# A change to a kernel

A Trainium2 kernel in raw Bass. Each change is traced through the code before it is run; then its result is given, and at the end why.

## The inputs

From the reference program:

~~~python
kernel_name = 'mk_xattn_ffn_d2_seqx_r4_e7d21c'
~~~

The reference program's inputs, by name, type and shape:

~~~text
x: float32 [4, 1024, 256]
ctx_1024: float32 [4, 154, 256]
mask_Bx1x1xS2_ik0: int32 [4, 1, 1, 154]
L0_xattn_W: float32 [256, 512]
L0_xattn_b: float32 [256]
L0_ffn_Wg: float32 [8, 256]
L0_ffn_W1: float32 [8, 512, 256]
L0_ffn_W2: float32 [8, 256, 512]
L0_ffn_W3: float32 [8, 512, 256]
L1_xattn_W_out: float32 [256, 256]
L1_ffn_w_gate: float32 [768, 256]
L1_ffn_w_up: float32 [768, 256]
L1_ffn_w_down: float32 [256, 768]
~~~

## The kernel

This version passes the check below. Parts that the changes do not touch are left out, as marked.

~~~python
from contextlib import ExitStack
import numpy as np
import concourse.bass as bass
from concourse import mybir
F32 = mybir.dt.float32
F32R = mybir.dt.float32r
BF16 = mybir.dt.bfloat16
I32 = mybir.dt.int32
U32 = mybir.dt.uint32
I16 = mybir.dt.int16
U16 = mybir.dt.uint16
ALU = mybir.AluOpType
ACT = mybir.ActivationFunctionType
AX = mybir.AxisListType
P = 128
B, L, D = 4, 1024, 256
N = B * L
NT = N // P
BT = L // P
DC = D // P
S2 = 154
SR = S2 - P
E, CAP, H = 8, 512, 512
# ... lines 24 to 28 left out
HI = 768
HIC = HI // P
QB = 32
EPS = 1e-5
STEP = 4
# ... lines 34 to 43 left out
def constants():
# ... lines 45 to 58 left out
    bits = np.broadcast_to((1 << np.arange(30, -1, -1)).astype(np.int32), (P, 31)).copy()
# ... lines 60 to 63 left out
class Chain:
    def __init__(self, eng, sem):
        self.eng, self.sem, self.n = eng, sem, 0
    def step(self, ins):
        ins.then_inc(self.sem, 1)
        self.n += 1
    def wait(self):
        self.eng.wait_ge(self.sem, self.n)
    def link(self, ins):
        self.step(ins)
        self.wait()
def skewed(eng, n, ahead, behind):
    ahead(0, 0)
    with eng.Fori(0, n // 2 - 1, 1) as i:
        ahead(i * 2 + 1, 1)
        behind(i * 2, 0)
        ahead(i * 2 + 2, 0)
        behind(i * 2 + 1, 1)
    ahead(n - 1, 1)
    behind(n - 2, 0)
    behind(n - 1, 1)
def skewed2(eng, n, ahead, behind):
    ahead(0, 0)
    ahead(1, 1)
    with eng.Fori(0, n // 2 - 1, 1) as i:
        for k in range(2):
            ahead(i * 2 + 2 + k, k)
            behind(i * 2 + k, k)
    behind(n - 2, 0)
    behind(n - 1, 1)
def chained(eng, n, body):
    with eng.Fori(0, n // 2 - 1, 1) as i:
        body(i * 2, 0, True)
# ... lines 97 to 102 stand in the diff
        body(i * 2 + 1, 1)
def norm_variance(dve, ch, stats, mean, var, tmp):
    ch.link(dve.tensor_tensor(mean, stats[:, :, 1], stats[:, :, 4], ALU.add))
    ch.step(dve.tensor_scalar(mean, mean, 0.5, None, ALU.mult))
    ch.step(dve.tensor_tensor(tmp, stats[:, :, 1], stats[:, :, 4], ALU.subtract))
    ch.link(dve.tensor_tensor(var, stats[:, :, 2], stats[:, :, 5], ALU.add))
    ch.step(dve.tensor_scalar(var, var, 1.0 / D, EPS, ALU.mult, ALU.add))
    ch.link(dve.tensor_tensor(tmp, tmp, tmp, ALU.mult))
    ch.link(dve.scalar_tensor_tensor(var, tmp, 0.25, var, ALU.mult, ALU.add))
def norm_rstd(dve, ch, root, var, rstd, tmp):
    ch.link(dve.reciprocal(rstd, root))
    ch.link(dve.tensor_tensor(tmp, rstd, rstd, ALU.mult))
    ch.link(dve.tensor_tensor(tmp, tmp, var, ALU.mult))
    ch.link(dve.tensor_scalar(tmp, tmp, -0.5, 1.5, ALU.mult, ALU.add))
    ch.link(dve.tensor_tensor(rstd, rstd, tmp, ALU.mult))
def build(nc, a, out):
    with ExitStack() as ctx:
        def sem(name):
            return ctx.enter_context(nc.semaphore(name))
        def sb(stack, name, shape, dt=F32):
            return stack.enter_context(nc.sbuf_tensor(name, shape, dt))
        bank = [ctx.enter_context(nc.psum_tensor(f"bank{i}", [P, 1024], F32)) for i in range(4)]
        x3_dram = nc.dram_tensor("x3_dram", (N, D), F32, kind="Internal").ap()
        x2_dram = nc.dram_tensor("x2_dram", (N, D), F32, kind="Internal").ap()
        row_dram = nc.dram_tensor("row_dram", (N, ROW), F32, kind="Internal").ap()
        def tiles(dram):
            return dram.rearrange("(t p) d -> p t d", p=P)
        def global_max(dve, ch, n, turned, at):
            ch.link(dve.tensor_reduce(amax[:], am[:, 0:n], AX.X, ALU.max))
            dve.wait_ge(turned, at + 1)
            ch.link(dve.tensor_reduce(am1[:], bank[3][0:1, 0:P], AX.X, ALU.max))
        def spread_max(pe, chain, turned, first):
            pe.wait_ge(chain, first)
            pe.transpose(bank[3][0:1, 0:P], amax[:], ident).then_inc(turned, 1)
            pe.wait_ge(chain, first + 1)
            pe.matmul(bank[3][:, 512:513], ones[0:1, :], am1[:], start=True, stop=True).then_inc(turned, 1)
# ... lines 139 to 141 left out
        x1 = sb(ctx, "x1", [P, NT, D])
# ... lines 143 to 149 left out
        wupT = sb(ctx, "wupT", [P, DC, HI])
        wgateT = sb(ctx, "wgateT", [P, DC, HI])
        wdownT = sb(ctx, "wdownT", [P, HIC, D])
        am = sb(ctx, "am", [P, 32])
        amax = sb(ctx, "amax", [P, 1])
        am1 = sb(ctx, "am1", [1, 1])
        qs = sb(ctx, "qs", [P, 12])
# ... lines 157 to 165 left out
        with ExitStack() as st:
# ... lines 167 to 171 left out
            x_in = [sem(f"x_in{b}") for b in range(B)]
            cst_in, ctx_in, wx_in = sem("cst_in"), sem("ctx_in"), sem("wx_in")
            a_dve, x_stat, x_root = sem("a_dve"), sem("x_stat"), sem("x_root")
            csum_done, csum_bc, bias_done, bias_bc = sem("csum_done"), sem("csum_bc"), sem("bias_done"), sem("bias_bc")
            with nc.Block() as block:
                @block.sync
                def _(sp):
                    sp.dma_start(cst[:], a["cst"]).then_inc(cst_in, 16)
                    for b in range(B):
                        sp.dma_start(xr[:, b * BT:(b + 1) * BT, :],
                                     tiles(a["x"])[:, b * BT:(b + 1) * BT, :]).then_inc(x_in[b], 16)
                @block.scalar
                def _(act):
                    act.dma_start(ctx_lo[:], a["ctx"][:, 0:P, :].rearrange("b s d -> s b d")).then_inc(ctx_in, 16)
                    act.dma_start(ctx_hi[:], a["ctx"][:, P:S2, :].rearrange("b s d -> s b d")).then_inc(ctx_in, 16)
                    act.dma_start(wx2T[:], a["wx2T"].rearrange("(c p) e -> p c e", p=P)).then_inc(wx_in, 16)
                    act.dma_start(b_bc[:], a["b"].rearrange("(o d) -> o d", o=1).broadcast_to([P, D])).then_inc(wx_in, 16)
                    act.dma_start(wx1T[:], a["wx1T"].rearrange("(c p) e -> p c e", p=P)).then_inc(wx_in, 16)
                    act.dma_start(wgT[:], a["wgT"].rearrange("(c p) e -> p c e", p=P)).then_inc(wx_in, 16)
                    act.wait_ge(x_stat, NT + 1)
                    act.activation(root[:], var[:], ACT.Sqrt).then_inc(x_root, 1)
                    act.wait_ge(wx_in, 64)
                @block.vector
                def _(dve):
# ... lines 196 to 206 left out
                    for b in range(B):
                        dve.tensor_tensor(bias[:, b, :], bank[1 + b // 2][:, (b % 2) * 512:(b % 2) * 512 + D], b_bc[:],
                                          ALU.add).then_inc(bias_bc, 1)
# ... lines 210 to 233 left out
        b_xn, b_t, b_xnT, b_mm, b_x1, b_st = (sem(n) for n in ("b_xn", "b_t", "b_xnT", "b_mm", "b_x1", "b_st"))
        b_dve, b_root, b_var, b_pre = sem("b_dve"), sem("b_root"), sem("b_var"), sem("b_pre")
        with nc.Block() as block:
            @block.vector
            def _(dve):
                ch = Chain(dve, b_dve)
                def normed(s, i):
                    dve.wait_ge(b_t, s + 1)
                    for k in range(STEP):
                        dve.tensor_scalar(xn[i][:, k, :], xr[:, s * STEP + k, :], mean[:, bass.ds(s * STEP + k, 1)],
                                          rstd[:, bass.ds(s * STEP + k, 1)], ALU.subtract, ALU.mult).then_inc(b_xn, 1)
                def added(s, i):
                    dve.wait_ge(b_mm, s + 1)
                    dve.wait_ge(b_pre, s + 1)
                    dve.tensor_tensor(x1[:, bass.ds(s * STEP, STEP), :], x1[:, bass.ds(s * STEP, STEP), :],
                                      bank[2 + i][:, :].rearrange("p (k d) -> p k d", k=STEP), ALU.add).then_inc(b_x1, 1)
                    dve.wait_ge(b_x1, s + 3)
                    for k in range(STEP):
                        dve.bn_stats(stats[:, s * STEP + k, :], x1[:, s * STEP + k, :]).then_inc(b_st, 1)
                dve.sem_inc(b_x1, 2)
# ... lines 254 to 260 left out
            def _(pe):
                pe.sem_inc(b_t, 2)
                def turned(s, i):
# ... lines 264 to 280 left out
            def _(act):
                act.sem_inc(b_xnT, 2)
                def copied(s, i):
                    act.wait_ge(b_t, s + 3)
                    act.copy(xnT[i][:].rearrange("p k c t -> p (k c t)"), bank[i][:, :]).then_inc(b_xnT, 1)
                act.preload_act_table(ACT.Sqrt)
                paired(act, NS, copied)
                act.wait_ge(b_var, 1)
                act.activation(root[:], var[:], ACT.Sqrt).then_inc(b_root, 1)
            @block.gpsimd
            def _(pool):
                for s in range(NS):
                    t = slice(s * STEP, (s + 1) * STEP)
                    b = s * STEP // BT
                    pool.tensor_tensor(x1[:, t, :], xr[:, t, :], bias[:, b:b + 1, :].broadcast_to([P, STEP, D]),
                                       ALU.add).then_inc(b_pre, 1)
        c_xn, c_t, c_xnT, c_mm, c_sc, c_x1 = (sem(n) for n in ("c_xn", "c_t", "c_xnT", "c_mm", "c_sc", "c_x1"))
        c_row = [sem(f"c_row{i}") for i in range(2)]
        with nc.Block() as block:
            @block.vector
            def _(dve):
                def normed(s, i):
                    dve.wait_ge(c_t, s + 1)
                    dve.wait_ge(c_row[i], s * 8 + (16 - 8 * i))
                    for k in range(STEP):
                        dve.tensor_scalar(xn[i][:, k, :], x1[:, s * STEP + k, :], mean[:, bass.ds(s * STEP + k, 1)],
                                          rstd[:, bass.ds(s * STEP + k, 1)], ALU.subtract, ALU.mult).then_inc(c_xn, 1)
# ... lines 308 to 311 left out
                dve.sem_inc(c_sc, 2)
                skewed2(dve, NS, normed, kept)
            @block.sync
            def _(sp):
                for i in range(2):
                    sp.sem_inc(c_row[i], 16)
                for b in range(B):
                    t = slice(b * BT, (b + 1) * BT)
                    sp.dma_start(tiles(x2_dram)[:, t, :], x1[:, t, :]).then_inc(c_x1, 16)
                def written(s, i):
                    sp.wait_ge(c_xn, s * STEP + STEP)
                    sp.dma_start(tiles(row_dram)[:, bass.ds(s * STEP, STEP), 0:D], xn[i][:]).then_inc(c_row[i], 16)
# ... lines 324 to 328 left out
            def _(pe):
                pe.sem_inc(c_t, 2)
                def turned(s, i):
# ... lines 332 to 348 left out
            def _(act):
                act.sem_inc(c_xnT, 2)
                def copied(s, i):
                    act.wait_ge(c_t, s + 3)
                    act.copy(xnT[i][:].rearrange("p k c t -> p (k c t)"), bank[i][:, :]).then_inc(c_xnT, 1)
                act.preload_act_table(ACT.Exp)
                paired(act, NS, copied)
        with ExitStack() as st:
            bits = sb(st, "bits", [P, 31], I32)
            byexp = sb(st, "byexp", [P, 2, E, SEG])
            sg = sb(st, "sg", [P, 2 * P])
# ... lines 360 to 373 left out
            wT = sb(st, "wT", [P, NT, E])
            idx32 = sb(st, "idx32", [32, E, 16], U32)
            sgn, cnt0, want, cnt, rowmax, negmax, star, need, sume, rsum = (small[:, i:i + 1] for i in range(10))
            d_dve, d_cnt, d_pe, d_act, d_bits, d_out = (sem(n) for n in ("d_dve", "d_cnt", "d_pe", "d_act", "d_bits", "d_out"))
            d_tot, d_wt, d_idx = sem("d_tot"), sem("d_wt"), sem("d_idx")
            NB = 31
            onesw = ones[:, 0:1].broadcast_to([P, 2 * P])
            with nc.Block() as block:
                @block.sync
                def _(sp):
                    sp.dma_start(bits[:], a["bits"]).then_inc(d_bits, 16)
                    sp.wait_ge(d_wt, 1)
                    sp.dma_start(tiles(row_dram)[:, :, D:ROW], wT[:]).then_inc(d_out, 16)
                    sp.wait_ge(d_idx, 1)
                    for g in range(CT):
                        sp.dma_start(idx[32 * g:32 * g + 32, :, :], idx32[:, :, CT * g:CT * g + CT]).then_inc(d_out, 16)
                    sp.wait_ge(d_out, 16 * (1 + CT))
# ... lines 391 to 468 left out
                def _(act):
                    act.wait_ge(d_dve, 12)
                    act.activation(v[:], sg[:], ACT.Exp, bias=negmax).then_inc(d_act, 1)
# ... lines 472 to 511 left out
        with ExitStack() as st:
# ... lines 513 to 521 left out
            gate = [sb(st, f"gate{i}", [P, CAP]) for i in range(2)]
# ... lines 523 to 530 left out
            with nc.Block() as block:
                @block.sync
                def _(sp):
                    def weights(e, i):
                        sp.wait_ge(e_y, e + 1)
                        sp.dma_start(w1[i][:], a["w1T"][bass.ds(e, 1)].rearrange("o (c p) h -> p (o c) h", p=P)).then_inc(e_w[i], 16)
                        sp.dma_start(w3[i][:], a["w3T"][bass.ds(e, 1)].rearrange("o (c p) h -> p (o c) h", p=P)).then_inc(e_w[i], 16)
                        sp.dma_start(w2[i][:], a["w2T"][bass.ds(e, 1)].rearrange("o (c p) d -> p (o c) d", p=P)).then_inc(e_w[i], 16)
                    paired(sp, E, weights)
# ... lines 540 to 592 left out
                def _(act):
                    act.sem_inc(e_xc, 1)
                    def copied(e, i):
                        act.wait_ge(e_xT, e + 3)
                        act.copy(xgT[i][:].rearrange("p c t -> p (c t)"), bank[0][:, :]).then_inc(e_xc, 1)
# ... lines 598 to 605 left out
                    at = 0
# ... lines 607 to 614 left out
                def _(pe):
                    pe.sem_inc(e_xT, 2)
                    pe.sem_inc(e_y, 2)
                    def turned(e, i):
# ... lines 619 to 646 left out
        with ExitStack() as st:
            f_in = [sem(f"f_in{b}") for b in range(B)]
            f_norm, f_st, f_root, f_var, f_cp, f_wt = (sem(n) for n in ("f_norm", "f_st", "f_root", "f_var", "f_cp", "f_wt"))
            with nc.Block() as block:
                @block.sync
                def _(sp):
                    for b in range(B):
                        t = slice(b * BT, (b + 1) * BT)
                        sp.dma_start(xr[:, t, :], tiles(x2_dram)[:, t, :]).then_inc(f_in[b], 16)
                @block.scalar
                def _(act):
                    for i, wT in enumerate((wupT, wgateT)):
                        for c in range(DC):
                            act.wait_ge(f_wt, i * DC + c + 1)
                            act.copy(wT[:, c, :], bank[i * DC + c][:, 0:HI]).then_inc(f_cp, 1)
                    for g in range(2):
                        act.wait_ge(f_wt, 2 * DC + g + 1)
                        act.copy(wdownT[:, g * 3:g * 3 + 3, :], bank[g][:, 0:3 * D].rearrange("p (c d) -> p c d", c=3)).then_inc(f_cp, 1)
                    act.wait_ge(f_var, 1)
                    act.activation(root[:], var[:], ACT.Sqrt).then_inc(f_root, 1)
# ... lines 667 to 679 left out
                def _(pe):
# ... lines 681 to 687 left out
                    for g in range(2):
                        for c in range(3):
                            for n in range(DC):
                                at = 2 * HIC * D + n * HI + (g * 3 + c) * P
# ... lines 692 to 694 left out
        with ExitStack() as st:
# ... lines 696 to 698 left out
            G, GH = 4, 4
            RR = GH * SR
# ... lines 701 to 741 left out
            ORDER = (0, 2, 1, 3)
# ... lines 743 to 746 left out
                def _(sp):
                    sp.dma_start(ctx_lo[:], a["ctx"][:, 0:P, :].rearrange("b s d -> s b d")).then_inc(g_in, 16)
                    sp.dma_start(ctx_hi[:], a["ctx"][:, P:S2, :].rearrange("b s d -> s b d")).then_inc(g_in, 16)
                    sp.dma_start(woT[:], a["woT"].rearrange("(c p) e -> p c e", p=P)).then_inc(g_in, 16)
                    sp.dma_start(tailones[:], a["tail"]).then_inc(g_in, 16)
                    sp.dma_start(mk_lo[:], a["maskT"][0:P, :]).then_inc(g_mk, 16)
                    sp.dma_start(mk_hi[:], a["maskT"][P:S2, :]).then_inc(g_mk, 16)
                    for h in range(GH):
                        sp.dma_start(mk_rr[h * SR:(h + 1) * SR, :], a["maskT"][P:S2, :]).then_inc(g_mk, 16)
                    sp.wait_ge(g_in, 64)
                @block.gpsimd
                def _(pool):
                    for t in (*K, *Kr, *Kb, *V, *Vr, *kx, *kxb, qx, qb, ones2):
                        pool.memset(t[:].bitcast(F32) if t.dtype == F32R else t[:], 0.0).then_inc(g_pool, 1)
# ... lines 761 to 783 left out
                def _(pe):
                    pe.wait_ge(g_dve, 3)
                    pe.matmul(TB[:, 0:B], ones, va_lo[:], start=True, stop=False)
                    pe.matmul(TB[:, 0:B], ones[0:SR, :], va_hi[:], start=False, stop=True).then_inc(g_any, 1)
# ... lines 788 to 797 left out
            with nc.Block() as block:
                @block.sync
                def _(sp):
                    def tails(b, i, at):
                        sp.wait_ge(g_done, b + 1)
                        for h in range(GH):
                            sp.dma_start(Vr[i][h * SR:(h + 1) * SR, :, h, :],
                                         a["ctx"][bass.ds(at, 1), P:S2, :].rearrange("o s (g h d) -> (o s) g h d", g=G, h=GH)[:, :, h, :]
                                         ).then_inc(g_vr[i], 16)
                    blocks(sp, lambda: tails(0, 0, 0), tails, lambda s, b, r, nx: None)
                    sp.wait_ge(g_vr[0], 16 * GH * 3)
                    sp.wait_ge(g_vr[1], 16 * GH * 2)
                @block.gpsimd
                def _(pool):
# ... lines 812 to 827 left out
                    def split(n):
                        pool.wait_ge(g_q, n * QT + QT)
                        pool.sem_inc(g_go, 1)
                        pool.tensor_copy(qx[:, :, :, 0:HD], q[:]).then_inc(g_qx, 1)
                        pool.tensor_copy(qx[:, :, :, 2 * HD:3 * HD], q[:]).then_inc(g_qx, 1)
                        pool.wait_ge(g_qx, n * 3 + 2)
                        pool.sem_inc(g_go, 1)
                        pool.tensor_tensor(qx[:, :, :, HD:2 * HD], q[:], qx[:, :, :, 0:HD].bitcast(F32), ALU.subtract).then_inc(g_qx, 1)
# ... lines 836 to 838 left out
                    def body(s, b, r, nx):
                        pool.wait_ge(g_tf, s * QT + QT)
                        split(s + 1)
                    blocks(pool, first, keys, body)
                @block.vector
                def _(dve):
# ... lines 845 to 859 left out
                    def queries(n, at):
                        dve.wait_ge(g_tb, n)
                        dve.wait_ge(g_qx, n * 3 + 1)
                        for dst, done in ((qb[:, :, :, 0:HD], g_qb), (q[:], g_q)):
                            for k in range(QT):
                                t = at * QT + k
                                dve.tensor_scalar(dst[:, k, :, :], xr[:, bass.ds(t, 1), :].rearrange("p o (h d) -> p (o h) d", d=HD),
                                                  mean[:, bass.ds(t, 1)], rstd[:, bass.ds(t, 1)], ALU.subtract, ALU.mult).then_inc(done, 1)
                    def maximum(n, m):
                        dve.wait_ge(g_mx, n * 16 + m + 1)
                        k, g = m // G, m % G
                        dve.tensor_reduce(qx[:, k, g * GH:(g + 1) * GH, MROW].rearrange("p (u h) -> p u h", u=2),
                                          (MX, TB)[m % 2][:].rearrange("p (u x) -> p u x", u=2)[:, :, 0:2 * S2].rearrange("p u (h s) -> p u h s", h=2),
                                          AX.X, ALU.max, negate=True).then_inc(g_red, 1)
                    def turned(n):
# ... lines 875 to 882 left out
                    def first():
                        dve.sem_inc(g_red, 2)
                        dve.sem_inc(g_n, 1)
                        dve.sem_inc(g_x3, 1)
                        dve.sem_inc(g_qx, 1)
                        for dst, done in ((qb[:, :, :, 0:HD], g_qb), (q[:], g_q)):
                            for k in range(QT):
                                dve.tensor_scalar(dst[:, k, :, :], xr[:, k, :].rearrange("p (h d) -> p h d", d=HD),
                                                  mean[:, k:k + 1], rstd[:, k:k + 1], ALU.subtract, ALU.mult).then_inc(done, 1)
# ... lines 892 to 895 left out
                    def body(s, b, r, nx):
# ... lines 897 to 908 left out
                        dve.tensor_tensor(x, x, OO[:].rearrange("p (k d) -> p k d", k=QT), ALU.add).then_inc(g_x3, 1)
# ... lines 910 to 914 left out
                def _(act):
                    act.preload_act_table(ACT.Exp)
                    def cast(n):
                        act.wait_ge(g_tb, n + 1)
                        act.copy(qTb[:].rearrange("p k g t -> p (k g t)"), TB[:].bitcast(BF16)).then_inc(g_qTb, 1)
                    def keys(b, i, at):
                        act.wait_ge(g_kt, b + 2)
                        act.wait_ge(g_done, b + 1)
                        for h in range(GH):
                            rows = slice(h * MW, (h + 1) * MW)
                            act.copy(Kb[i][rows, :, h, :], SP_[rows, 0:G * S2 // 2].bitcast(BF16).rearrange("p (g s) -> p g s", g=G)).then_inc(g_Kb, 1)
                    def outputs(s, h):
                        act.wait_ge(g_pv, s * units + (h + 1) * (units // 2) + 2)
                        act.wait_ge(g_n, s * 16 + h * 8 + 1)
                        act.copy(ob[h][:], OO[:]).then_inc(g_ob, 1)
                    def turned(n):
                        for f in range(QT - 1):
                            act.wait_ge(g_tf, n * QT + f + 1)
                            act.copy(qT[:, :, f, :], (MX, TB)[f % 2][:].rearrange("p (n t) -> p n t", n=PR)).then_inc(g_qTa, 1)
                    def first():
                        act.sem_inc(g_p, 2)
                        act.sem_inc(g_ob, 1)
# ... lines 937 to 939 left out
                    def body(s, b, r, nx):
                        if r == 0:
                            act.wait_ge(g_mc, s * 2 + 4)
                        for n in range(units):
# ... lines 944 to 946 left out
                            rows, at = (P, 0) if h < GH else (RR, 2)
                            act.activation(pr[n % 2][0:rows, :], SP_[0:rows, (n % 2) * half:(n % 2 + 1) * half], ACT.Exp,
                                           bias=mcol[b][0:rows, at + 1:at + 2], scale=mcol[b][0:rows, at:at + 1]).then_inc(g_p, 1)
# ... lines 950 to 957 left out
                def _(pe):
# ... lines 959 to 997 left out
                    def first():
                        pe.sem_inc(g_kt, 1)
                        pe.sem_inc(g_done, 2)
                        pe.sem_inc(g_pv, 2)
# ... lines 1002 to 1008 left out
                    def body(s, b, r, nx):
                        def score(n):
# ... lines 1011 to 1013 left out
                            if h < GH:
                                at = g * GH + ORDER[h]
# ... lines 1016 to 1022 left out
                        def values(n):
# ... lines 1024 to 1029 left out
                            if h < GH:
                                at = g * GH + ORDER[h]
                                rows = slice(at % 8 // 2 * 32, at % 8 // 2 * 32 + 32)
                                for o, w in enumerate((V[b][:, at // 2, at % 2, :], ones2[:, at % 2, :])):
                                    mm = pe.matmul(OO[rows, o * half:(o + 1) * half], w, pr[n % 2][:, :], start=(at % 2 == 0), stop=False,
                                                   skip_group_check=True)
                            else:
                                rows = slice(g % 2 * 64, g % 2 * 64 + 64)
                                for o, w in enumerate((Vr[b][:, g, :, :].rearrange("r h d -> r (h d)"), tailones[:])):
                                    mm = pe.matmul(OO[rows, o * half:(o + 1) * half], w, pr[n % 2][0:RR, :], start=False, stop=True,
                                                   skip_group_check=True)
# ... lines 1041 to 1065 left out
                        if r == 1:
                            pe.sem_inc(g_done, 1)
                    def next_keys(b, i, at):
                        pe.wait_ge(g_qTa, b * 6)
                        pe.wait_ge(g_qTd, b * 2)
                        keys(b, i, at)
                    blocks(pe, first, next_keys, body)
        QMAX = 32767.0
        MAGIC = 1.5 * 2.0 ** 23
        xqT = x1[:].rearrange("p t d -> p (t d)").rearrange("p (c t) -> p c t", c=DC)
        with ExitStack() as st:
            xn = sb(st, "hxn", [P, NT, D])
            xq = [sb(st, f"xq{i}", [P, STEP, D]) for i in range(2)]
            h_x3, h_dve, h_var, h_root, h_xn, h_am, h_pe, h_xq, h_t, h_xqT = (
                sem("h_" + n) for n in "x3 dve var root xn am pe xq t xqT".split())
            with nc.Block() as block:
                @block.sync
                def _(sp):
                    for b in range(B):
                        t = slice(b * BT, (b + 1) * BT)
                        sp.dma_start(tiles(x3_dram)[:, t, :], xr[:, t, :]).then_inc(h_x3, 16)
                    sp.wait_ge(h_x3, 16 * B)
                @block.vector
                def _(dve):
                    ch = Chain(dve, h_dve)
# ... lines 1091 to 1094 left out
                    def largest(s, i):
                        for k in range(STEP):
                            t = s * STEP + k
                            dve.tensor_scalar(xn[:, t, :], xr[:, t, :], mean[:, bass.ds(t, 1)], rstd[:, bass.ds(t, 1)],
                                              ALU.subtract, ALU.mult).then_inc(h_xn, 1)
                        dve.wait_ge(h_xn, s * STEP + STEP)
                        dve.tensor_reduce(am[:, bass.ds(s, 1)], xn[:, bass.ds(s * STEP, STEP), :], AX.XY, ALU.max,
                                          apply_absolute_value=True).then_inc(h_am, 1)
                    paired(dve, NS, largest)
                    dve.wait_ge(h_am, NS)
                    global_max(dve, ch, NS, h_pe, 0)
                    dve.wait_ge(h_pe, 2)
                    ch.link(dve.tensor_scalar(qs[:, 0:1], bank[3][:, 512:513], 1.0 / QMAX, 1e-12, ALU.mult, ALU.max))
                    ch.link(dve.reciprocal(qs[:, 1:2], qs[:, 0:1]))
                    def quantized(s, i):
                        dve.wait_ge(h_t, s + 1)
                        dve.tensor_scalar(xq[i][:], xn[:, bass.ds(s * STEP, STEP), :], qs[:, 1:2], MAGIC, ALU.mult, ALU.add).then_inc(h_xq, 1)
                    paired(dve, NS, quantized)
                @block.scalar
                def _(act):
                    act.preload_act_table(ACT.Sqrt)
                    act.wait_ge(h_var, 1)
                    act.activation(root[:], var[:], ACT.Sqrt).then_inc(h_root, 1)
                    act.sem_inc(h_xqT, 2)
                    def rounded(s, i):
                        act.wait_ge(h_t, s + 3)
                        act.activation(xqT[:, :, bass.ds(s * STEP * P, STEP * P)], bank[i][:].rearrange("p (c t) -> p c t", c=DC),
                                       ACT.Copy, bias=-MAGIC).then_inc(h_xqT, 1)
                    paired(act, NS, rounded)
                @block.tensor
                def _(pe):
                    spread_max(pe, h_dve, h_pe, 13)
                    pe.sem_inc(h_t, 2)
                    def turned(s, i):
                        pe.wait_ge(h_xq, s + 1)
                        pe.wait_ge(h_xqT, s + 1)
                        for k in range(STEP):
                            for c in range(DC):
                                mm = pe.transpose(bank[i][:, (c * STEP + k) * P:(c * STEP + k + 1) * P],
                                                  xq[i][:, k, c * P:(c + 1) * P], ident)
                        mm.then_inc(h_t, 1)
                    paired(pe, NS, turned)
        resid.close()
        TB_ = 512
        NB_ = N // TB_
        PAIRS = HIC // 2
        big = ctx.enter_context(ExitStack())
# ... lines 1142 to 1214 stand in the diff
                    ch.link(dve.tensor_scalar(qs[:, 10:11], qs[:, 4:5], 1.0 / 65536, None, ALU.mult))
                    ch.link(dve.tensor_tensor(qs[:, 11:12], bank[3][:, 512:513], qs[:, 10:11], ALU.mult))
# ... lines 1217 to 1233 stand in the diff
                    ch.link(dve.tensor_tensor(qs[:, 10:11], qs[:, 6:7], qs[:, 2:3], ALU.mult))
                    ch.link(dve.tensor_tensor(qs[:, 11:12], bank[3][:, 512:513], qs[:, 10:11], ALU.mult))
                    ch.link(dve.tensor_scalar(qs[:, 8:9], qs[:, 11:12], 1.0 / QMAX, 1e-12, ALU.mult, ALU.max))
                    ch.link(dve.reciprocal(qs[:, 11:12], qs[:, 8:9]))
                    ch.link(dve.tensor_tensor(qs[:, 9:10], qs[:, 11:12], qs[:, 10:11], ALU.mult))
# ... lines 1239 to 1260 stand in the diff
                @block.sync
# ... lines 1262 to 1271 stand in the diff
                    for i in range(2):
# ... lines 1273 to 1308 stand in the diff
           L1_xattn_W_out, L1_ffn_w_gate, L1_ffn_w_up, L1_ffn_w_down):
    import concourse.bacc as bacc
    from concourse.bass_utils import run_bass_kernel_spmd as run
    def turned(w):
        return np.ascontiguousarray(np.swapaxes(np.asarray(w), -1, -2))
    cst, bits = constants()
    arrays = {
        "x": np.ascontiguousarray(np.asarray(x).reshape(N, D)),
        "ctx": np.ascontiguousarray(ctx_1024),
        "maskT": turned(np.asarray(mask_Bx1x1xS2_ik0).reshape(B, S2)),
        "wx1T": turned(np.asarray(L0_xattn_W)[:, :D]), "wx2T": turned(np.asarray(L0_xattn_W)[:, D:]),
        "b": np.ascontiguousarray(L0_xattn_b), "wgT": turned(L0_ffn_Wg),
        "w1T": turned(L0_ffn_W1), "w2T": turned(L0_ffn_W2), "w3T": turned(L0_ffn_W3),
        "woT": turned(L1_xattn_W_out),
        "w_gate": np.ascontiguousarray(L1_ffn_w_gate), "w_up": np.ascontiguousarray(L1_ffn_w_up),
        "w_down": np.ascontiguousarray(L1_ffn_w_down),
        "cst": cst, "bits": bits, "tail": tail_ones(),
    }
    nc = bacc.Bacc("TRN2", target_bir_lowering=False, num_devices=1)
    aps = {k: nc.dram_tensor(f"in_{k}", v.shape, mybir.dt.from_np(v.dtype), kind="ExternalInput").ap()
           for k, v in arrays.items()}
    out = nc.dram_tensor("out", (N, D), F32, kind="ExternalOutput").ap()
# ... lines 1331 to 1333 left out
~~~

## The check

Each version is built for the chip and then run in the instruction-level simulator with its race detector on. The run must end, and the outputs must be finite and agree with the reference within bounds. A version can fail by a data race, a semaphore race, a deadlock, NaN or inf, wrong values, a read of memory that it has not written, or a refusal by the build. The simulator fills memory that was never written with NaN and refuses most reads of bytes that still belong to an earlier tile.

## Change 1, to the kernel above

~~~diff
--- before.py
+++ after.py
@@ -97,6 +97,20 @@
         body(i * 2 + 1, 1, True)
     body(n - 2, 0, True)
     body(n - 1, 1, False)
+def deep(eng, n, k, ahead, behind):
+    ahead(0, 0)
+    with eng.Fori(0, n // k - 1, 1) as i:
+        for j in range(k):
+            ahead(i * k + j + 1, (j + 1) % k)
+            behind(i * k + j, j)
+    for s in range(n - k, n):
+        if s + 1 < n:
+            ahead(s + 1, (s + 1) % k)
+        behind(s, s % k)
+def turns(eng, n, k, body):
+    with eng.Fori(0, n // k, 1) as i:
+        for j in range(k):
+            body(i * k + j, j)
 def paired(eng, n, body):
     with eng.Fori(0, n // 2, 1) as i:
         body(i * 2, 0)
@@ -1142,73 +1156,98 @@
         fb = sb(big, "fb", [P, HIC, N])
         upst = ctx.enter_context(ExitStack())
         upq = sb(upst, "upq", [P, HIC, N], I16)
-        for stage, wT in (("up", wupT), ("gate", wgateT)):
-            i_mm, i_f, i_am, i_dve, i_pe, i_q = (sem(f"{stage}_" + n) for n in "mm f am dve pe q".split())
-            with nc.Block() as block:
-                @block.tensor
-                def _(pe):
-                    pe.sem_inc(i_f, PAIRS)
-                    with pe.Fori(0, NB_, 1) as s:
-                        for j in range(PAIRS):
-                            pe.wait_ge(i_f, s * PAIRS + j + 1)
-                            for m in range(2):
-                                for c in range(DC):
-                                    mm = pe.matmul(bank[j][:, m * TB_:(m + 1) * TB_], wT[:, c, (j * 2 + m) * P:(j * 2 + m + 1) * P],
-                                                   xqT[:, c, bass.ds(s * TB_, TB_)], start=(c == 0), stop=(c == DC - 1))
-                            mm.then_inc(i_mm, 1)
-                    spread_max(pe, i_dve, i_pe, 1)
-                @block.scalar
-                def _(act):
-                    with act.Fori(0, NB_, 1) as s:
-                        for j in range(PAIRS):
-                            act.wait_ge(i_mm, s * PAIRS + j + 1)
-                            act.copy(fb[:, j * 2:j * 2 + 2, bass.ds(s * TB_, TB_)],
-                                     bank[j][:].rearrange("p (m t) -> p m t", m=2)).then_inc(i_f, 1)
-                @block.vector
-                def _(dve):
-                    ch = Chain(dve, i_dve)
-                    with dve.Fori(0, NB_, 1) as s:
-                        for j in range(PAIRS):
-                            dve.wait_ge(i_f, s * PAIRS + j + 1 + PAIRS)
-                            dve.tensor_reduce(am[:, bass.ds(s * PAIRS + j, 1)], fb[:, j * 2:j * 2 + 2, bass.ds(s * TB_, TB_)],
-                                              AX.XY, ALU.max, apply_absolute_value=True).then_inc(i_am, 1)
-                    dve.wait_ge(i_am, NB_ * PAIRS)
-                    global_max(dve, ch, NB_ * PAIRS, i_pe, 0)
-                    dve.wait_ge(i_pe, 2)
-                    at = 2 if stage == "up" else 4
+        NC = NB_ * PAIRS
+        u_mm, u_f, u_am, u_dve, u_pe, u_q = (sem("u_" + n) for n in "mm f am dve pe q".split())
+        with nc.Block() as block:
+            @block.tensor
+            def _(pe):
+                def products(wT, base, s):
+                    for j in range(PAIRS):
+                        pe.wait_ge(u_f, s * PAIRS + base + j + 1)
+                        for m in range(2):
+                            for c in range(DC):
+                                mm = pe.matmul(bank[j][:, m * TB_:(m + 1) * TB_], wT[:, c, (j * 2 + m) * P:(j * 2 + m + 1) * P],
+                                               xqT[:, c, bass.ds(s * TB_, TB_)], start=(c == 0), stop=(c == DC - 1))
+                        mm.then_inc(u_mm, 1)
+                pe.sem_inc(u_f, PAIRS)
+                with pe.Fori(0, NB_, 1) as s:
+                    products(wupT, 0, s)
+                products(wgateT, NC, 0)
+                spread_max(pe, u_dve, u_pe, 1)
+                with pe.Fori(1, NB_, 1) as s:
+                    products(wgateT, NC, s)
+                spread_max(pe, u_dve, u_pe, 1 + 1 + 4 + 1)
+            @block.scalar
+            def _(act):
+                def copied(base, s, j):
+                    act.wait_ge(u_mm, s * PAIRS + base + j + 1)
+                    act.copy(fb[:, j * 2:j * 2 + 2, bass.ds(s * TB_, TB_)],
+                             bank[j][:].rearrange("p (m t) -> p m t", m=2)).then_inc(u_f, 1)
+                with act.Fori(0, NB_, 1) as s:
+                    for j in range(PAIRS):
+                        copied(0, s, j)
+                with act.Fori(0, NB_, 1) as s:
+                    for j in range(PAIRS):
+                        act.wait_ge(u_q, s * PAIRS + j + 1)
+                        copied(NC, s, j)
+            @block.vector
+            def _(dve):
+                ch = Chain(dve, u_dve)
+                def largest(base, s, j):
+                    dve.wait_ge(u_f, s * PAIRS + base + j + 1 + PAIRS)
+                    dve.tensor_reduce(am[:, bass.ds(s * PAIRS + j, 1)], fb[:, j * 2:j * 2 + 2, bass.ds(s * TB_, TB_)],
+                                      AX.XY, ALU.max, apply_absolute_value=True).then_inc(u_am, 1)
+                def scaled(base, turned, at):
+                    dve.wait_ge(u_am, base + NC)
+                    global_max(dve, ch, NC, u_pe, turned)
+                    dve.wait_ge(u_pe, turned + 2)
                     ch.link(dve.tensor_tensor(qs[:, 10:11], bank[3][:, 512:513], qs[:, 0:1], ALU.mult))
                     ch.link(dve.tensor_scalar(qs[:, at:at + 1], qs[:, 10:11], 1.0 / QMAX, 1e-12, ALU.mult, ALU.max))
                     ch.link(dve.reciprocal(qs[:, 11:12], qs[:, at:at + 1]))
                     ch.link(dve.tensor_tensor(qs[:, at + 1:at + 2], qs[:, 11:12], qs[:, 0:1], ALU.mult))
-                    if stage == "up":
-                        for j in range(HIC):
-                            dve.tensor_scalar(upq[:, j, :], fb[:, j, :], qs[:, 3:4], None, ALU.mult).then_inc(i_q, 1)
+                with dve.Fori(0, NB_, 1) as s:
+                    for j in range(PAIRS):
+                        largest(0, s, j)
+                scaled(0, 0, 2)
+                with dve.Fori(0, NB_, 1) as s:
+                    for j in range(PAIRS):
+                        dve.tensor_scalar(upq[:, j * 2:j * 2 + 2, bass.ds(s * TB_, TB_)], fb[:, j * 2:j * 2 + 2, bass.ds(s * TB_, TB_)],
+                                          qs[:, 3:4], None, ALU.mult).then_inc(u_q, 1)
+                        largest(NC, s, j)
+                scaled(NC, 2, 4)
         with ExitStack() as st:
+            W = 2 * TB_
             xtmp = x1[:].rearrange("p t d -> p (t d)")
-            gq = [xtmp[:, i * 1024:i * 1024 + 512].bitcast(I16) for i in range(2)]
-            sg = [xtmp[:, 2048 + i * 1024:2048 + (i + 1) * 1024] for i in range(2)]
-            sq = [xtmp[:, 4096 + i * 1024:4096 + i * 1024 + 512].bitcast(U16) for i in range(2)]
-            k_gq, k_sg, k_sq, k_g, k_am, k_dve, k_pe = (sem("k_" + n) for n in "gq sg sq g am dve pe".split())
-            NC = NB_ * PAIRS
+            NB4 = 4
+            gq = [xtmp[:, i * TB_:(i + 1) * TB_].bitcast(I16) for i in range(NB4)]
+            sq = [xtmp[:, (NB4 + i) * TB_:(NB4 + i + 1) * TB_].bitcast(U16) for i in range(NB4)]
+            sg = [xtmp[:, (NB4 + i) * W:(NB4 + i + 1) * W] for i in range(NB4)]
+            k_gq, k_sg, k_sq, k_g, k_am, k_dve, k_pe, k_go = (sem("k_" + n) for n in "gq sg sq g am dve pe go".split())
             fc = fb[:].rearrange("p c t -> p (c t)")
             uc = upq[:].rearrange("p c t -> p (c t)")
             with nc.Block() as block:
                 @block.vector
                 def _(dve):
                     ch = Chain(dve, k_dve)
-                    def integers(n, i):
+                    def rounded(n, i):
+                        dve.wait_ge(k_sg, n + 1)
                         dve.wait_ge(k_g, n + 1)
-                        dve.tensor_scalar(gq[i], fc[:, bass.ds(n * 1024, 1024)], qs[:, 5:6], None, ALU.mult).then_inc(k_gq, 1)
+                        dve.tensor_scalar(sq[i], sg[i], 65536.0, 65535.0, ALU.mult, ALU.min).then_inc(k_sq, 1)
+                    def largest(n, base):
+                        dve.wait_ge(k_g, n + base + NB4 + 1)
+                        dve.tensor_reduce(am[:, bass.ds(n, 1)], fc[:, bass.ds(n * W, W)], AX.X, ALU.max,
+                                          apply_absolute_value=True).then_inc(k_am, 1)
                     def gated(n, i):
-                        dve.wait_ge(k_sg, n + 1)
-                        dve.tensor_scalar(sq[i], sg[i], 65536.0, 65535.0, ALU.mult, ALU.min).then_inc(k_sq, 1)
-                        dve.wait_ge(k_sq, n + 1)
-                        dve.tensor_tensor(fc[:, bass.ds(n * 1024, 1024)], gq[i], sq[i], ALU.mult).then_inc(k_g, 1)
-                        dve.wait_ge(k_g, n + 3)
-                        dve.tensor_reduce(am[:, bass.ds(n, 1)], fc[:, bass.ds(n * 1024, 1024)], AX.X, ALU.max,
-                                          apply_absolute_value=True).then_inc(k_am, 1)
-                    dve.sem_inc(k_g, 2)
-                    skewed(dve, NC, integers, gated)
+                        dve.wait_ge(k_sq, n + NB4 + 1)
+                        dve.tensor_tensor(fc[:, bass.ds(n * W, W)], gq[i], sq[i], ALU.mult).then_inc(k_g, 1)
+                        largest(n, 0)
+                    def timed_up(n, i):
+                        dve.wait_ge(k_gq, n + NC + 1)
+                        dve.tensor_tensor(fc[:, bass.ds(n * W, W)], gq[i], uc[:, bass.ds(n * W, W)], ALU.mult).then_inc(k_g, 1)
+                        largest(n, NC)
+                    dve.sem_inc(k_g, NB4)
+                    dve.sem_inc(k_sq, NB4)
+                    deep(dve, NC, NB4, rounded, gated)
                     dve.wait_ge(k_am, NC)
                     global_max(dve, ch, NC, k_pe, 0)
                     dve.wait_ge(k_pe, 2)
@@ -1217,17 +1256,7 @@
                     ch.link(dve.tensor_scalar(qs[:, 6:7], qs[:, 11:12], 1.0 / QMAX, 1e-12, ALU.mult, ALU.max))
                     ch.link(dve.reciprocal(qs[:, 11:12], qs[:, 6:7]))
                     ch.link(dve.tensor_tensor(qs[:, 7:8], qs[:, 11:12], qs[:, 10:11], ALU.mult))
-                    def gate_integers(n, i):
-                        dve.wait_ge(k_g, NC + n + 1)
-                        dve.tensor_scalar(gq[i], fc[:, bass.ds(n * 1024, 1024)], qs[:, 7:8], None, ALU.mult).then_inc(k_gq, 1)
-                    def timed_up(n, i):
-                        dve.wait_ge(k_gq, NC + n + 1)
-                        dve.tensor_tensor(fc[:, bass.ds(n * 1024, 1024)], gq[i], uc[:, bass.ds(n * 1024, 1024)],
-                                          ALU.mult).then_inc(k_g, 1)
-                        dve.wait_ge(k_g, NC + n + 3)
-                        dve.tensor_reduce(am[:, bass.ds(n, 1)], fc[:, bass.ds(n * 1024, 1024)], AX.X, ALU.max,
-                                          apply_absolute_value=True).then_inc(k_am, 1)
-                    skewed(dve, NC, gate_integers, timed_up)
+                    turns(dve, NC, NB4, timed_up)
                     dve.wait_ge(k_am, 2 * NC)
                     global_max(dve, ch, NC, k_pe, 2)
                     dve.wait_ge(k_pe, 4)
@@ -1239,22 +1268,33 @@
                 @block.scalar
                 def _(act):
                     act.preload_act_table(ACT.Sigmoid)
+                    def integers(n, i, base, factor):
+                        act.wait_ge(k_g, n + base + 1)
+                        act.sem_inc(k_go, 1)
+                        act.activation(gq[i], fc[:, bass.ds(n * W, W)], ACT.Copy, scale=factor).then_inc(k_gq, 1)
                     def sigmoid(n, i):
+                        integers(n, i, 0, qs[:, 5:6])
                         act.wait_ge(k_gq, n + 1)
-                        act.wait_ge(k_g, n + 1)
+                        act.wait_ge(k_sq, n + 1)
                         act.activation(sg[i], gq[i], ACT.Sigmoid, scale=qs[:, 4:5]).then_inc(k_sg, 1)
-                    paired(act, NC, sigmoid)
+                    turns(act, NC, NB4, sigmoid)
+                    act.wait_ge(k_dve, 2 + 5)
+                    turns(act, NC, NB4, lambda n, i: integers(n, i, NC, qs[:, 7:8]))
                 @block.tensor
                 def _(pe):
                     spread_max(pe, k_dve, k_pe, 1)
                     spread_max(pe, k_dve, k_pe, 1 + 1 + 5 + 1)
         upst.close()
         with ExitStack() as st:
-            oi = [sb(st, f"oi{i}", [P, HIC, TB_], I16) for i in range(2)]
-            oq = [x1[:].rearrange("p t d -> p (t d)")[:, i * 3072:(i + 1) * 3072].rearrange("p (c t) -> p c t", c=HIC) for i in range(2)]
-            x3 = [sb(st, f"x3_{i}", [P, STEP, D]) for i in range(2)]
-            y = [sb(st, f"y{i}", [P, STEP, D]) for i in range(2)]
-            m_i, m_q, m_mm, m_y = (sem("m_" + n) for n in "i q mm y".split())
+            OW = HIC * TB_
+            xtmp = x1[:].rearrange("p t d -> p (t d)")
+            oi = [xtmp[:, i * OW // 2:(i + 1) * OW // 2].bitcast(I16).rearrange("p (c t) -> p c t", c=HIC) for i in range(2)]
+            x3, y = ([xtmp[:, OW + (2 * n + i) * STEP * D:OW + (2 * n + i + 1) * STEP * D].rearrange("p (k d) -> p k d", k=STEP)
+                      for i in range(2)] for n in range(2))
+            oh = [sb(st, f"oh{i}", [P, HIC, TB_], F32R) for i in range(2)]
+            ol = sb(st, "ol", [P, HIC, TB_], F32R)
+            wh, wl = sb(st, "wh", [P, HIC, D], F32R), sb(st, "wl", [P, HIC, D], F32R)
+            m_i, m_h, m_l, m_mm, m_y, m_w, m_go = (sem("m_" + n) for n in "i h l mm y w go".split())
             m_x = [sem(f"m_x{i}") for i in range(2)]
             m_out = [sem(f"m_out{i}") for i in range(2)]
             with nc.Block() as block:
@@ -1262,10 +1302,10 @@
                 def _(sp):
                     def loaded(s, i):
                         sp.wait_ge(m_y, s + 1)
-                        sp.dma_start(x3[i][:], tiles(x3_dram)[:, bass.ds(s * STEP, STEP), :]).then_inc(m_x[i], 16)
+                        sp.dma_start(x3[i], tiles(x3_dram)[:, bass.ds(s * STEP, STEP), :]).then_inc(m_x[i], 16)
                     def stored(s, i):
                         sp.wait_ge(m_y, s + 3)
-                        sp.dma_start(tiles(out)[:, bass.ds(s * STEP, STEP), :], y[i][:]).then_inc(m_out[i], 16)
+                        sp.dma_start(tiles(out)[:, bass.ds(s * STEP, STEP), :], y[i]).then_inc(m_out[i], 16)
                     for i in range(2):
                         sp.sem_inc(m_out[i], 16)
                     skewed(sp, NB_, loaded, stored)
@@ -1273,36 +1313,49 @@
                         sp.wait_ge(m_out[i], 16 + 16 * (NB_ // 2))
                 @block.vector
                 def _(dve):
-                    def integers(s, i):
-                        dve.wait_ge(m_q, s + 1)
-                        dve.tensor_scalar(oi[i][:], fb[:, :, bass.ds(s * TB_, TB_)], qs[:, 9:10], None, ALU.mult).then_inc(m_i, 1)
+                    def remainders(s, i):
+                        dve.wait_ge(m_h, s + 1)
+                        dve.wait_ge(m_mm, s + 2)
+                        dve.tensor_tensor(ol[:], oi[i], oh[i][:].bitcast(F32), ALU.subtract).then_inc(m_l, 1)
                     def added(s, i):
                         dve.wait_ge(m_mm, s + 3)
                         dve.wait_ge(m_x[i], s * 8 + (16 - 8 * i))
                         dve.wait_ge(m_out[i], s * 8 + (16 - 8 * i))
-                        dve.scalar_tensor_tensor(y[i][:].rearrange("p k d -> p (k d)"), bank[i][:], qs[:, 8:9],
-                                                 x3[i][:].rearrange("p k d -> p (k d)"), ALU.mult, ALU.add).then_inc(m_y, 1)
+                        dve.scalar_tensor_tensor(y[i].rearrange("p k d -> p (k d)"), bank[i][:], qs[:, 8:9],
+                                                 x3[i].rearrange("p k d -> p (k d)"), ALU.mult, ALU.add).then_inc(m_y, 1)
+                    dve.tensor_copy(wh[:], wdownT[:]).then_inc(m_w, 1)
+                    dve.wait_ge(m_w, 1)
+                    dve.tensor_tensor(wl[:], wdownT[:], wh[:].bitcast(F32), ALU.subtract).then_inc(m_w, 1)
                     dve.sem_inc(m_y, 2)
-                    skewed(dve, NB_, integers, added)
+                    dve.sem_inc(m_l, 2)
+                    skewed(dve, NB_, remainders, added)
                 @block.scalar
                 def _(act):
-                    act.sem_inc(m_q, 2)
-                    def widened(s, i):
+                    def integers(s, i):
+                        act.wait_ge(m_l, s + 1)
+                        act.sem_inc(m_go, 1)
+                        act.activation(oi[i], fb[:, :, bass.ds(s * TB_, TB_)], ACT.Copy, scale=qs[:, 9:10]).then_inc(m_i, 1)
                         act.wait_ge(m_i, s + 1)
                         act.wait_ge(m_mm, s + 1)
-                        act.copy(oq[i], oi[i][:]).then_inc(m_q, 1)
-                    paired(act, NB_, widened)
+                        act.copy(oh[i][:], oi[i]).then_inc(m_h, 1)
+                    paired(act, NB_, integers)
                 @block.tensor
                 def _(pe):
                     pe.sem_inc(m_mm, 2)
                     def product(s, i):
-                        pe.wait_ge(m_q, s + 3)
+                        pe.wait_ge(m_h, s + 1)
                         pe.wait_ge(m_y, s + 1)
-                        for k in range(STEP):
-                            for c in range(HIC):
-                                mm = pe.matmul(bank[i][:, k * D:(k + 1) * D], oq[i][:, c, k * P:(k + 1) * P], wdownT[:, c, :],
-                                               start=(c == 0), stop=(c == HIC - 1))
+                        for o, ws in ((oh[i], (wh, wl)), (ol, (wh,))):
+                            if o is ol:
+                                pe.wait_ge(m_l, s + 3)
+                            for k in range(STEP):
+                                for w in ws:
+                                    for c in range(HIC):
+                                        mm = pe.matmul(bank[i][:, k * D:(k + 1) * D], o[:, c, k * P:(k + 1) * P], w[:, c, :],
+                                                       start=(o is not ol and w is wh and c == 0 and k % 2 == 0), stop=(o is ol and c == HIC - 1),
+                                                       skip_group_check=True)
                         mm.then_inc(m_mm, 1)
+                    pe.wait_ge(m_w, 2)
                     paired(pe, NB_, product)
     return nc
 def kernel(x, ctx_1024, mask_Bx1x1xS2_ik0, L0_xattn_W, L0_xattn_b, L0_ffn_Wg, L0_ffn_W1, L0_ffn_W2, L0_ffn_W3,
~~~

### Trace

1. Hunks in order.
 - `deep` and `turns` are added: k-slot loop drivers.
 - The up and gate blocks merge into one: bank[0..3], fb, upq, am, qs, and semaphores u_mm, u_f, u_am, u_dve, u_pe, u_q.
 - The gating block gets four slots of gq/sq/sg in x1; the int16 conversion moves from Vector to Scalar; k_go is new.
 - `gate_integers` goes, and the second pass uses `turns`.
 - The down stage puts oi, x3 and y in x1, adds F32R tiles oh, ol, wh and wl, and uses m_h, m_l, m_w and m_go. The matmul becomes three partial products in one accumulation.

2. Loop drivers. With n=24, k=4, `deep` runs ahead(0), then i=0..4: the first trip is ahead(1),behind(0) … ahead(4),behind(3), and the last ends at ahead(20),behind(19). The tail does ahead(21),behind(20) … behind(23). Each chunk occurs once, in slot n%4. `turns` covers 0..23.

3. Merged block, PE side. NB_=8, PAIRS=3, NC=24. u_f starts at 3. The first gate product waits for 0+24+0+1=25, so 22 up copies are done, and copy 21 (s=7, j=0) is the last of bank[0]. The gate s=0 products need only up copies. `spread_max(pe, u_dve, u_pe, 1)` follows. Could the gate copy and the scaling wait on each other? Scalar waits `u_q` for the gate copies, Vector produces u_q after `scaled`, and `scaled` needs spread_max. spread_max comes after gate s=0 only, which needs no gate copy. Gate s=1 waits for 28, the first gate copy, after PE has already issued spread_max. No cycle.

4. Chain counts. Up: global_max links 1 and 2, then four more to 6. Gate: global_max links 7 and 8. `1 + 1 + 4 + 1` is 7. u_pe reaches 2, then 3 and 4; `scaled(NC, 2, 4)` waits for 3 and 4. bank[3] is rewritten only after chain 7, past the last read of its earlier contents. amax is rewritten after Vector waited u_pe 2, so the first transpose has read it.

5. Overwriting fb by the gate. Scalar's gate copy n waits u_q n+1, attached to the scaling that reads exactly that fb chunk. The up reduction was earlier covered by `u_am` 24. Vector's gate reduction waits n+24+1+3, copy 24+n. am columns 0..23 are reused after chain link 1 of `global_max`. The order holds at n=0, 12 and 23.

6. x1 slots in the gating block. x1 holds 32·256=8192 fp32. gq: 0..2048, sq: 2048..4096, sg: (4+i)·1024, 4096..8192. A 512-word slot bitcast to 16 bits holds 1024 elements. Disjoint, ending exactly at the end of x1.

7. Gating, first pass. k_g and k_sq start at 4.
 - Scalar n=4 writes gq[0] after k_g≥5, so gated(0) has read it. It waits `k_gq` 5 before the sigmoid reads gq, and `k_sq` 5, so rounded(0) has read sg[0].
 - Vector rounded(4) waits k_sg 5 and k_g 5, so sq[0] is free. gated(n) waits k_sq n+5, which is rounded(n).
 - The write to fc chunk n follows Scalar's read of it: rounded(n) waited k_sg n+1, which follows k_gq n+1.
 - `largest` waits k_g n+5, gated(n) itself.
 Startup: Scalar may run four chunks ahead and Vector's tail consumes chunk 23. No stall.

8. Gating, second pass. The links up to and including qs[:,7:8] are two in global_max plus five, so `k_dve` 2+5 publishes qs 7. The next maximum needs 8, and the unchanged spread_max gives 1+1+5+1=8. k_g is then 28; Scalar n=4 waits 29, timed_up(0). timed_up waits k_gq n+25, and `largest` with base 24 waits n+29. Vector waits k_am 48. Later chain writes touch qs 10, 11, 8 and 9, not 7.

9. Is the Scalar conversion legal and equal in value? `ACT.Copy` with a per-partition scale from qs and an int16 output in SBUF. The Trainium skill, on the Scalar activation page, says an activation is func(scale·in+bias) with scale as immediate or [128,1] pointer, computed in fp32. It does not say how the int16 conversion rounds. The old Vector conversion also relied on the output conversion, and the printed lines give no reason for a difference; a small residual doubt stays. Scales keep magnitudes at about 32767.

10. Space in the down stage. upq held 6·4096·2=49152 bytes per partition and is closed before. oh: 2·12288=24576, ol 12288, wh and wl 6144 each: 49152. The same bytes, so the peak does not grow. In x1, oi: 0..3072, x3: 3072..5120, y: 5120..7168, below 8192.

11. Down-stage handshakes. m_l, m_mm and m_y start at 2.
 - Scalar s=2 writes oi[0] after m_l≥3, so remainders(0) has read oi[0] and oh[0]. It writes oh[0] after m_mm≥3, product(0).
 - Vector remainders(1) writes the single ol after m_mm≥3, product(0).
 - PE product(0): m_h 1, m_y 1, then m_l 3, remainders(0).
 Could `skewed` lock? Vector issues remainders(1) before added(0). It waits for product(0), which needs only remainders(0). Then added(0) (m_mm 3), then remainders(2) (m_h 3, m_mm 4). Product(1) needs m_y 2 and m_l 4, both met. Product(2) needs m_y 3, from added(0), already issued. The last trip, s=7: remainders(7) waits m_mm 9, product(6), which needs m_y 7 = added(4). Closed. SP's loads and stores keep their m_y counts.

12. Weights. `wh` is written, m_w 1 is waited, `wl` is written, and PE waits m_w 2 before any product. The initial m_l and m_y increments come later on Vector, so nothing waits on them first. wdownT comes from an earlier block.

13. Accumulation. bank[i] spans two 2 KiB banks; k=0,1 lie in one, k=2,3 in the other. start is set only for oh, wh, c=0 and k=0 or 2. The Trainium skill, PSUM page, says that flag clears written bits over the whole 2 KiB bank and a matmul without it overwrites where the bit is clear. So k=1's first matmul overwrites its own columns, and k=0's data remain. The wl and ol passes add. All outputs cover 128 partitions. stop falls on the ol pass, c=5; m_mm is on the last matmul. Both operands are F32R tiles written as F32R by Scalar or Vector, so no plain fp32 tile reaches the matmul under that dtype. The dropped ol·wl is second order.

14. Weighing. The riskiest new access is the single ol, written while the previous product may still read it; `dve.wait_ge(m_mm, s + 2)` closes it. Doubt rests on the Scalar int16 rounding and on builder checks not printed. No concrete fault was found, so the forecast is a run that agrees with the reference.

Verdict before the run: it passes the check (chance of passing: 82 in 100).

### Result

The version passed the check.

## Why change 1 passed

A near version deadlocked:

~~~text
DeadlockException: Deadlock detected!
simulate(): machine quiescent with 17 timeline(s) still parked — deadlock:
  Core 0: DVE waits for ACT, ACT waits for DVE.
  The program has branches, so an instruction said to be still to come may never run.
  Core 0: DVE is stuck at I-6801 (EventSemaphore, just before kernel.py:1220): k_sg (Sem218) is 1 and must be >= 2. ACT I-6970 (Activation, kernel.py:1263) adds 1 on each pass of its loop, and ACT is stuck in that loop at I-6974; 3 more instructions would add to it.
[cut]
~~~

From that version to this one (the hunks that bear on the fault; 2 others are left out):

~~~diff
--- before.py
+++ after.py
@@ -98,4 +98,18 @@
     body(n - 2, 0, True)
     body(n - 1, 1, False)
+def deep(eng, n, k, ahead, behind):
+    ahead(0, 0)
+    with eng.Fori(0, n // k - 1, 1) as i:
+        for j in range(k):
+            ahead(i * k + j + 1, (j + 1) % k)
+            behind(i * k + j, j)
+    for s in range(n - k, n):
+        if s + 1 < n:
+            ahead(s + 1, (s + 1) % k)
+        behind(s, s % k)
+def turns(eng, n, k, body):
+    with eng.Fori(0, n // k, 1) as i:
+        for j in range(k):
+            body(i * k + j, j)
 def paired(eng, n, body):
     with eng.Fori(0, n // 2, 1) as i:
@@ -1205,7 +1219,8 @@
             W = 2 * TB_
             xtmp = x1[:].rearrange("p t d -> p (t d)")
-            gq = [xtmp[:, i * W:i * W + TB_].bitcast(I16) for i in range(2)]
-            sg = [xtmp[:, (2 + i) * W:(3 + i) * W] for i in range(2)]
-            sq = [xtmp[:, (4 + i) * W:(4 + i) * W + TB_].bitcast(U16) for i in range(2)]
+            NB4 = 4
+            gq = [xtmp[:, i * TB_:(i + 1) * TB_].bitcast(I16) for i in range(NB4)]
+            sq = [xtmp[:, (NB4 + i) * TB_:(NB4 + i + 1) * TB_].bitcast(U16) for i in range(NB4)]
+            sg = [xtmp[:, (NB4 + i) * W:(NB4 + i + 1) * W] for i in range(NB4)]
             k_gq, k_sg, k_sq, k_g, k_am, k_dve, k_pe, k_go = (sem("k_" + n) for n in "gq sg sq g am dve pe go".split())
             fc = fb[:].rearrange("p c t -> p (c t)")
@@ -1220,9 +1235,9 @@
                         dve.tensor_scalar(sq[i], sg[i], 65536.0, 65535.0, ALU.mult, ALU.min).then_inc(k_sq, 1)
                     def largest(n, base):
-                        dve.wait_ge(k_g, n + base + 3)
+                        dve.wait_ge(k_g, n + base + NB4 + 1)
                         dve.tensor_reduce(am[:, bass.ds(n, 1)], fc[:, bass.ds(n * W, W)], AX.X, ALU.max,
                                           apply_absolute_value=True).then_inc(k_am, 1)
                     def gated(n, i):
-                        dve.wait_ge(k_sq, n + 3)
+                        dve.wait_ge(k_sq, n + NB4 + 1)
                         dve.tensor_tensor(fc[:, bass.ds(n * W, W)], gq[i], sq[i], ALU.mult).then_inc(k_g, 1)
                         largest(n, 0)
@@ -1231,7 +1246,7 @@
                         dve.tensor_tensor(fc[:, bass.ds(n * W, W)], gq[i], uc[:, bass.ds(n * W, W)], ALU.mult).then_inc(k_g, 1)
                         largest(n, NC)
-                    dve.sem_inc(k_g, 2)
-                    dve.sem_inc(k_sq, 2)
-                    skewed(dve, NC, rounded, gated)
+                    dve.sem_inc(k_g, NB4)
+                    dve.sem_inc(k_sq, NB4)
+                    deep(dve, NC, NB4, rounded, gated)
                     dve.wait_ge(k_am, NC)
                     global_max(dve, ch, NC, k_pe, 0)
@@ -1259,10 +1274,11 @@
                         act.activation(gq[i], fc[:, bass.ds(n * W, W)], ACT.Copy, scale=factor).then_inc(k_gq, 1)
                     def sigmoid(n, i):
+                        integers(n, i, 0, qs[:, 5:6])
                         act.wait_ge(k_gq, n + 1)
                         act.wait_ge(k_sq, n + 1)
                         act.activation(sg[i], gq[i], ACT.Sigmoid, scale=qs[:, 4:5]).then_inc(k_sg, 1)
-                    skewed(act, NC, lambda n, i: integers(n, i, 0, qs[:, 5:6]), sigmoid)
+                    turns(act, NC, NB4, sigmoid)
                     act.wait_ge(k_dve, 2 + 5)
-                    paired(act, NC, lambda n, i: integers(n, i, NC, qs[:, 7:8]))
+                    turns(act, NC, NB4, lambda n, i: integers(n, i, NC, qs[:, 7:8]))
                 @block.tensor
                 def _(pe):
~~~

The easiest place to break is the ring between Scalar and Vector in the first gating pass. `deep` issues `rounded(1)` before `gated(0)`, and `rounded(1)` waits `k_sg` 2, so Scalar must finish `sigmoid(1)` without needing `gated(0)`. Here `integers(n, i, 0, qs[:, 5:6])` stands inside `sigmoid`, and `dve.sem_inc(k_g, NB4)` starts `k_g` at 4. Scalar passes chunks 0 to 3 first. Only chunk 4 waits `k_g` 5, which `gated(0)` supplies.

The near version had two slots, `k_g` starting at 2, and `skewed` on Scalar with `integers` ahead. Scalar's order was integers 0, integers 1, sigmoid 0, integers 2, sigmoid 1. `integers(2)` waited `k_g` 3, so `gated(0)`. That stood behind `rounded(1)` on Vector, which waited for sigmoid 1. The message matches: `k_sg` "is 1 and must be >= 2", with ACT stuck in its loop. ACT's own wait is cut from the message; that it is the `k_g` wait follows from the code.

The rule comes from the code: an engine issuing in order cannot pass a wait whose increment depends on work queued behind it. By the counts, either the move of `integers` or the four slots alone would break the cycle (not run).

On a chip. No chip run of this version is shown, and a pass in the simulator leaves that open.

The trace in hindsight. The forecast was right. Step 7 decided it: it gave the starting value 4 and the Scalar wait on `gated(0)` at n=4. Its "No stall" was brief and never set `rounded(1)` before `gated(0)`, the order that deadlocked the near version.

Step 12 is false at "so nothing waits on them first": `act.wait_ge(m_l, s + 1)` and `sp.wait_ge(m_y, s + 1)` at s=0 wait for exactly those initial increments. This is harmless, since Vector's path to them needs neither engine.

The pass settles step 9's doubt about the int16 conversion for the simulator only, and step 14's doubt about builder checks.

To carry over. When two in-order engines pass slots round a ring and both issue one step ahead, write out both issue orders for the first trips, and check that the slot credits cover the combined lead.
